# A change to a kernel

A Trainium2 kernel in Tile for eight cores. Each change is traced through the code before it is run; then its result is given, and at the end why.

## The inputs

From the reference program:

~~~python
kernel_name = 'mk_sandwich_d1_jaxref_r4_050e3d'
_drawn_inputs = setup_float32
def setup_float32(seed: int=0):
    np.random.seed(seed)
    _w = jnp.asarray
    def _L0_attn_setup():
        import jax, jax.numpy as jnp
        import numpy as np
        H = 1024
        D = H // 4
        key = jax.random.key(0)
        k1, k2, k3, k4, k5 = jax.random.split(key, 5)
        x = jax.random.normal(k1, (4, 1024, H), dtype=jnp.float32)
        s_in = 1.0 / np.sqrt(H)
        Wqkv = jax.random.normal(k2, (H, 3 * D), dtype=jnp.float32) * s_in
        bqkv = jax.random.normal(k3, (3 * D,), dtype=jnp.float32) * 0.01
        Wo = jax.random.normal(k4, (D, H), dtype=jnp.float32) * (1.0 / np.sqrt(D))
        bo = jax.random.normal(k5, (H,), dtype=jnp.float32) * 0.01
        return {'x': x, 'Wqkv': Wqkv, 'bqkv': bqkv, 'Wo': Wo, 'bo': bo}
    _L0_attn_in = _L0_attn_setup()
    def _L0_ffn_setup():
        import jax, jax.numpy as jnp
        import numpy as np
        D = 1024
        F = 2752
        B, S = (4, 512)
        key = jax.random.key(0)
        k_x, k_g, k_u, k_d = jax.random.split(key, 4)
        scale = 0.02
        return {'x': jax.random.normal(k_x, (B, S, D), dtype=jnp.float32), 'W_gate': jax.random.normal(k_g, (F, D), dtype=jnp.float32) * scale, 'W_up': jax.random.normal(k_u, (F, D), dtype=jnp.float32) * scale, 'W_down': jax.random.normal(k_d, (D, F), dtype=jnp.float32) * scale}
    _L0_ffn_in = _L0_ffn_setup()
    _d = {'L0_attn_x': _L0_attn_in['x'], 'L0_attn_Wqkv': _L0_attn_in['Wqkv'], 'L0_attn_bqkv': _L0_attn_in['bqkv'], 'L0_attn_Wo': _L0_attn_in['Wo'], 'L0_attn_bo': _L0_attn_in['bo'], 'L0_ffn_W_gate': _L0_ffn_in['W_gate'], 'L0_ffn_W_up': _L0_ffn_in['W_up'], 'L0_ffn_W_down': _L0_ffn_in['W_down']}
    _x0 = _d['L0_attn_x']
    _d['L0_attn_x'] = jax.random.normal(jax.random.fold_in(jax.random.key(0), 1), (1, 2048, 1024), dtype=_x0.dtype)
    del _x0
    return _d
def setup_float32(seed=0):
    import zlib
    import numpy as np
    out = dict(_drawn_inputs(seed))
    spreads = {}
    factors = {}
    for name, (base, spread) in spreads.items():
        noise = np.random.default_rng([zlib.crc32(name.encode()), seed]).standard_normal(out[name].shape)
        drawn = base * np.exp(spread * noise) if base else spread * noise
        out[name] = jnp.asarray(drawn.astype(out[name].dtype))
    for name, factor in factors.items():
        out[name] = (out[name] * factor).astype(out[name].dtype)
    return out
def setup_inputs():
    return {k: jnp.asarray(v).astype(jnp.bfloat16) for k, v in setup_float32(0).items()}
~~~

## The kernel

This version passes the check below.

~~~python
import contextlib
from concourse import mybir
from concourse.libnrt import get_dma_mask_from_physical, logical_to_physical_core_id
from concourse.libnrt import PhysicalAddress
from concourse.masks import make_identity
BF = mybir.dt.bfloat16
F32 = mybir.dt.float32
ACT = mybir.ActivationFunctionType
ALU = mybir.AluOpType
AX = mybir.AxisListType
CORES = ("core_a", "core_b", "hbm")
GROUP = [list(range(8))]
P = 128
NT = 22
CH = [0, 8, 14, 22]
D1 = 11
DW = 130
EPS = 1e-5
STEPS = [(0, 32), (32, 32), (64, 32), (96, 32)]
OUT_ENGINES = 8
def input_shard_spec():
    return {
        "L0_attn_x": (None, CORES, None),
        "L0_ffn_W_gate": (None, CORES),
        "L0_ffn_W_up": (None, CORES),
        "L0_ffn_W_down": (CORES, None),
    }
def route_to_first(arm):
    first = arm.logical - arm.logical % 8
    dst = logical_to_physical_core_id(first, arm.node_id_4 & 1, trn_type="TRN2")
    mask = get_dma_mask_from_physical(arm.pa.phys, dst)
    taken = [e for e in range(16) if mask >> e & 1][-OUT_ENGINES:]
    assert len(taken) == OUT_ENGINES
    pa = PhysicalAddress.from_phys(dst, node_id=arm.node_id_4)
    return pa, sum(1 << e for e in taken)
def kernel(tc, ins, outs):
    nc = tc.nc
    out = outs[0]
    x_in = ins["L0_attn_x"]
    wqkv_in, bqkv_in = ins["L0_attn_Wqkv"], ins["L0_attn_bqkv"]
    wo_in, bo_in = ins["L0_attn_Wo"], ins["L0_attn_bo"]
    wg_in, wu_in, wd_in = ins["L0_ffn_W_gate"], ins["L0_ffn_W_up"], ins["L0_ffn_W_down"]
    ET = mybir.EngineType
    def after(inst, earlier, why):
        tc.add_manual_dep(inst.ins, earlier.ins.name,
                          mybir.DependencyInfo(mybir.DependencyClass.Sync, mybir.DependencyReason.DATA), reason=why)
    es = contextlib.ExitStack()
    with es:
        keep = es.enter_context(tc.sbuf_pool(name="keep", bufs=1))
        natp = es.enter_context(tc.sbuf_pool(name="natp", bufs=1))
        ps_s = es.enter_context(tc.psum_pool(name="ps_s", bufs=4))
        ps_t = es.enter_context(tc.psum_pool(name="ps_t", bufs=2))
        ps_a = es.enter_context(tc.psum_pool(name="ps_a", bufs=2))
        ev_ug = keep.tile([P, 8, 2 * 2752], BF, name="ev_ug")
        ev_u, ev_g = ev_ug[:, :, 0:2752], ev_ug[:, :, 2816:5504]
        ev_d = keep.tile([P, 8, NT, DW], BF, name="ev_d")
        ev_k = keep.tile([P, 8, 2, 256], BF, name="ev_k")
        ev_v = keep.tile([P, 8, 2, 256], BF, name="ev_v")
        wt = keep.tile([P, 4, D1 * DW], BF, name="wt")
        wt1, wt2 = wt[:, 0:2, :], wt[:, 2:4, :]
        nat2 = keep.tile([P, 2752], BF, name="nat2")
        xb = keep.tile([P, 2, 1024], BF, name="xb")
        qt = keep.tile([P, 2, 256], BF, name="qt")
        vst = keep.tile([P, 2, 256], BF, tag="vst", name="vst")
        bo2 = keep.tile([P, 1024], BF, name="bo2")
        bv = keep.tile([P, 256], BF, tag="bv", name="bv")
        bqk_b = keep.tile([P, 4], BF, name="bqk_b")
        bqk = keep.tile([P, 4], F32, name="bqk")
        ident_mean = keep.tile([P, DW], BF, name="ident_mean")
        ident = ident_mean[:, 0:P]
        mhalf = keep.tile([P, 1], F32, name="mhalf")
        stats = keep.tile([P, 2, 12], F32, name="stats")
        mv = keep.tile([P, 2, 3, 2], F32, name="mv")
        rs = keep.tile([P, 2, 3, 1], F32, name="rs")
        mx = keep.tile([P, 2, 7], F32, name="mx")
        sm = keep.tile([P, 2, 8], F32, name="sm")
        epst = keep.tile([P, 1], F32, name="epst")
        hl = keep.tile([P, P], BF, name="hl")
        cv = keep.tile([P, 2, 4], F32, name="cv")
        wo = natp.tile([P, 2, 1024], BF, tag="wo", name="wo")
        nat0 = natp.tile([P, NT * P], BF, tag="n0", name="nat0")
        nat1 = natp.tile([P, CH[2] * P], BF, tag="n1", name="nat1")
        xn2T1 = natp.tile([P, 8, P], BF, name="xn2T1")
        xn = wt2[:, :, 0:1024]
        es.enter_context(tc.manual_schedule(engines={ET.PE, ET.Activation, ET.DVE, ET.Pool, ET.SP}))
        def flat(ap):
            return ap.rearrange("p a b -> p (a b)")
        def load_nat(dst, src, c, at=0):
            j0, j1 = CH[c], min(CH[c + 1], 21)
            done = nc.sync.dma_start(out=dst[:, (j0 - at) * P:(j1 - at) * P].rearrange("p (j d) -> p j d", j=j1 - j0),
                                     in_=src[0:2688, :].rearrange("(p j) d -> p j d", j=21)[:, j0:j1, :])
            if c == 2:
                nc.sync.dma_start(out=dst[0:64, (21 - at) * P:(22 - at) * P], in_=src[2688:2752, :])
            return done
        def ln_half(t, h, src, eps=None):
            nc.vector.bn_stats(stats[:, t, 6 * h:6 * h + 6], src)
            if h == 1 and isinstance(eps, float):
                nc.vector.tensor_scalar_add(stats[:, t, 2:3], stats[:, t, 2:3], eps)
            elif h == 1 and eps is not None:
                nc.vector.tensor_tensor(out=stats[:, t, 2:3], in0=stats[:, t, 2:3], in1=eps, op=ALU.add)
        def inv_sqrt(dst, src):
            nc.gpsimd.tensor_tensor(out=dst, in0=src, in1=mhalf[:], op=ALU.pow)
        def ln_finish(t, i, table=False):
            nc.vector.bn_aggr(mv[:, t, i, :], stats[:, t, :])
            if table:
                nc.scalar.activation(rs[:, t, i, :], mv[:, t, i, 1:2], ACT.Abs_reciprocal_sqrt, bias=epst[:])
                return
            inv_sqrt(rs[:, t, i, :], mv[:, t, i, 1:2])
        def transpose8(dst, src_blocks, copies, pool=ps_t, tag="pt"):
            n = len(src_blocks) // len(copies)
            pt = pool.tile([P, 8, P], BF, tag=tag, name="pt")
            for j, s in enumerate(src_blocks):
                nc.tensor.transpose(pt[:, j, :], s, ident)
            for i, copy in enumerate(copies):
                copy(dst[:, i * n:(i + 1) * n, :], pt[:, i * n:(i + 1) * n, :])
        coll = tc.collective(
            replica_groups=GROUP, shared_outs=[ev_k[:], ev_v[:], ev_ug[:], ev_d[:]], sems=12)
        def bcast(i, *pairs):
            inc = sum(cc.remote_dma_broadcast_einops(dst, src, remote_sem=cc.sems[i], repeat="R p f -> S p R f")
                      for dst, src in pairs)
            cc.wait_inc(cc.sems[i], inc, acquire=[dst for dst, _ in pairs])
        with tc.sbuf_pool(name="early", bufs=1) as ep:
            wqkv = ep.tile([P, 8, 768], BF, name="wqkv")
            xnT = ep.tile([P, 8, 256], BF, name="xnT")
            kst = ep.tile([P, 2, 256], BF, name="kst")
            wq_src = wqkv_in.rearrange("(k p) f -> p k f", p=P)
            def load_w(c):
                nc.sync.dma_start(out=wqkv[:, :, c * 256:(c + 1) * 256], in_=wq_src[:, :, c * 256:(c + 1) * 256])
            nc.gpsimd.memset(epst[:], EPS)
            nc.gpsimd.memset(bo2[:], 0.0)
            nc.gpsimd.memset(hl[:], 0.0)
            nc.gpsimd.memset(nat0[64:P, 21 * P:22 * P], 0.0)
            for t in range(2):
                for eng, hs in ((nc.sync, slice(0, 512)), (nc.scalar, slice(512, 1024))):
                    eng.dma_start(out=xb[:, t, hs], in_=x_in[0, t * P:(t + 1) * P, hs])
            nc.vector.memset(kst[:], 0.0)
            nc.scalar.activation(sm[:, 0, 0:1], epst[:], ACT.Abs_reciprocal_sqrt)
            load_nat(nat0, wg_in, 0)
            load_w(1)
            load_w(0)
            load_w(2)
            u_load = load_nat(nat1, wu_in, 0)
            load_nat(nat0, wg_in, 1)
            wo_load = nc.sync.dma_start(out=wo[:], in_=wo_in.rearrange("(k p) c -> p k c", p=P))
            load_nat(nat1, wu_in, 1)
            nc.scalar.dma_start(out=bqk_b[:], in_=bqkv_in[0:512].rearrange("(k p) -> p k", p=P))
            nc.scalar.dma_start(out=bv[:], in_=bqkv_in[512:768].unsqueeze(0).broadcast_to([P, 256]))
            for at in (0, 32):
                nc.scalar.dma_start(out=bo2[at:at + 2, :], in_=bo_in[:].unsqueeze(0).broadcast_to([2, 1024]))
            nc.vector.memset(wt1[:, :, CH[1] * P:], 0.0)
            warm = ps_s.tile([P, 512], F32, tag="s", name="warm")
            def warm_up(n):
                for i in range(n):
                    nc.tensor.matmul(warm[:], lhsT=kst[:, 0, 0:P], rhs=flat(kst[:]), start=True, stop=True)
            warm_up(9)
            make_identity(nc, ident)
            nc.gpsimd.memset(ident_mean[:, P:DW], -1.0 / 1024.0)
            nc.gpsimd.memset(mhalf[:], -0.5)
            cc = coll.__enter__()
            def gu_tiles(dst, natt, j0, j1, copy, pool=ps_t, tag="pt", at=0):
                pt = pool.tile([P, 8, P], BF, tag=tag, name="pt")
                for j in range(j0, j1):
                    nc.tensor.transpose(pt[:, j - j0, :], natt[:, (j - at) * P:(j - at + 1) * P], ident)
                n = min(j1 * P, 2752) - j0 * P
                copy(dst[:, 0:n], flat(pt[:])[:, 0:n])
            def gu_part(slot, natt, c, copy, pool=ps_t, tag="pt", at=0):
                gu_tiles(slot, natt, CH[c], CH[c + 1], copy, pool, tag, at)
            def gu_pair(slot, ev, c, part=slice(0, 8)):
                lo, hi = CH[c] + part.start, min(CH[c + 1], CH[c] + part.stop)
                w = min(hi * P, 2752) - lo * P
                return ev[:, :, lo * P:lo * P + w], slot[:, part.start * P:part.start * P + w]
            def gu_send(sem, *pairs):
                bcast(sem, *(gu_pair(*p) for p in pairs))
            pending = []
            gu_part(wt1[:, 0, :], nat0, 0, lambda *evac: pending.append(evac), ps_a, "acc")
            ln_half(0, 0, xb[:, 0, 0:512])
            ln_half(0, 1, xb[:, 0, 512:1024])
            ln_half(1, 0, xb[:, 1, 0:512])
            ln_finish(0, 0, table=True)
            ln_half(1, 1, xb[:, 1, 512:1024])
            ln_finish(1, 0, table=True)
            nc.gpsimd.tensor_copy(bqk[:], bqk_b[:])
            for t in range(2):
                nc.vector.tensor_scalar(out=xn[:, t, :], in0=xb[:, t, :], scalar1=mv[:, t, 0, 0:1],
                                        scalar2=rs[:, t, 0, :], op0=ALU.subtract, op1=ALU.mult)
            for t in range(2):
                both = [nc.scalar.copy, nc.vector.tensor_copy]
                for h, copy in enumerate(both[::-1] if t == 0 else both):
                    transpose8(xnT[:, 4 * h:4 * h + 4, t * P:(t + 1) * P],
                               [xn[:, t, k * P:(k + 1) * P] for k in range(4 * h, 4 * h + 4)], [copy],
                               *((ps_t, "pt") if t == 0 else (ps_s, "s")))
            nc.vector.tensor_copy(*pending.pop())
            for t in range(2):
                kps = ps_s.tile([P, 2, P], F32, tag="s", name="kps")
                for dh in range(2):
                    for k in range(8):
                        nc.tensor.matmul(kps[:, dh, :], lhsT=wqkv[:, k, 256 + dh * P:256 + (dh + 1) * P],
                                         rhs=xnT[:, k, t * P:(t + 1) * P], start=(k == 0), stop=(k == 7))
                for dh in range(2):
                    kdone = nc.scalar.activation(kst[:, t, dh * P:(dh + 1) * P], kps[:, dh, :], ACT.Identity,
                                                 bias=bqk[:, 2 + dh:3 + dh])
                bcast(t, (ev_k[:, :, t, :], kst[:, t, :]))
            after(u_load, kdone, "K first")
            for dh in range(2):
                qps = ps_s.tile([P, 256], F32, tag="s", name="qps")
                for k in range(8):
                    nc.tensor.matmul(qps[:], lhsT=wqkv[:, k, dh * P:(dh + 1) * P],
                                     rhs=xnT[:, k, :], start=(k == 0), stop=(k == 7))
                nc.scalar.activation(qt[:, dh, :], qps[:], ACT.Identity, bias=bqk[:, dh:dh + 1])
            nc.scalar.activation(sm[:, 0, 0:1], bqk[:, 0:1], ACT.Exp, scale=0.0)
            def value_rows(t):
                vps = ps_a.tile([P, 256], F32, tag="acc", name="vps")
                for k in range(8):
                    nc.tensor.matmul(vps[:], lhsT=xnT[:, k, t * P:(t + 1) * P],
                                     rhs=wqkv[:, k, 512:768], start=(k == 0), stop=(k == 7))
                vdone = nc.vector.tensor_tensor(out=vst[:, t, :], in0=vps[:], in1=bv[:], op=ALU.add)
                bcast(2 + t, (ev_v[:, :, t, :], vst[:, t, :]))
                return vdone
            value_rows(0)
            vdone = value_rows(1)
            after(load_nat(nat0, wg_in, 2), vdone, "V first")
            def one_bank():
                return ps_s.tile([P, 512], F32, tag="s", name="s")
            def scores(t, i):
                s = ps_a.tile([P, 512], F32, tag="acc", name="s") if (t == 1 and i < 2) else one_bank()
                for dh in range(2):
                    nc.tensor.matmul(s[:], lhsT=qt[:, dh, t * P:(t + 1) * P],
                                     rhs=ev_k[:, 2 * i:2 * i + 2, :, dh * P:(dh + 1) * P],
                                     start=(dh == 0), stop=(dh == 1))
                return s
            def row_max(t, i, s, parts="both"):
                if parts != "combine":
                    nc.vector.reduce_max(mx[:, t, i:i + 1], s[:], axis=AX.X)
                if parts == "reduce":
                    return
                if i == 1:
                    nc.vector.tensor_scalar(out=mx[:, t, 4:5], in0=mx[:, t, 0:1], scalar1=mx[:, t, 1:2],
                                            scalar2=-1.0 / 16.0, op0=ALU.max, op1=ALU.mult)
                elif i > 1:
                    nc.vector.scalar_tensor_tensor(out=mx[:, t, 8 - i:9 - i], in0=mx[:, t, i:i + 1], scalar=-1.0 / 16.0,
                                                   in1=mx[:, t, 4:5] if i == 2 else mx[:, t, 6:7],
                                                   op0=ALU.mult, op1=ALU.min)
            sA, prA, sB, prB = [], [], [], []
            for i in range(4):
                sA.append(scores(0, i))
                row_max(0, i, sA[i])
        lp = es.enter_context(tc.sbuf_pool(name="late", bufs=1, reuse_waits="tile"))
        prT = lp.tile([P, 16, P], BF, tag="prT", name="prT")
        oT = nat2[:, 0:256].rearrange("p (a b) -> p a b", b=P)
        denT = nat2[:, 256:384]
        att = [None, None]
        x2 = [None, None]
        def exps(t, c, s):
            pr = lp.tile([P, 1024], BF, tag="pr", bufs=2, name="pr")
            for b in range(2):
                i = 2 * c + b
                nc.scalar.activation(pr[:, b * 512:(b + 1) * 512], s[i][:], ACT.Exp, bias=mx[:, t, 4 + c:5 + c],
                                     scale=1.0 / 16.0, accum_out=sm[:, t, i:i + 1])
            return pr
        def rescale(t, pr):
            nc.vector.tensor_scalar_mul(pr[:], pr[:], sm[:, t, 4:5])
        def factor(t):
            nc.scalar.activation(sm[:, t, 4:5], mx[:, t, 4:5], ACT.Exp, bias=mx[:, t, 5:6], scale=-1.0)
        def filler(n, pool=ps_t, tag="pt"):
            pt = pool.tile([P, 512], F32, tag=tag, name="filler")
            for i in range(n):
                nc.tensor.matmul(pt[:], lhsT=qt[:, 0, 0:P], rhs=flat(qt[:]), start=True, stop=True)
        def prob_T(g, pr, copies, pool=ps_t, tag="pt"):
            transpose8(prT[:, 8 * g:8 * g + 8, :], [pr[:, j * P:(j + 1) * P] for j in range(8)], copies, pool, tag)
        def denominators(t):
            den, part = sm[:, t, 5:6], sm[:, t, 7:8]
            pool = nc.gpsimd
            pool.tensor_tensor(out=part, in0=sm[:, t, 2:3], in1=sm[:, t, 3:4], op=ALU.add)
            pool.tensor_tensor(out=den, in0=sm[:, t, 0:1], in1=sm[:, t, 1:2], op=ALU.add)
            pool.tensor_tensor(out=den, in0=den, in1=sm[:, t, 4:5], op=ALU.mult)
            pool.tensor_tensor(out=den, in0=den, in1=part, op=ALU.add)
        def denominators_bf16(t):
            den, pool = sm[:, t, 5:6], nc.gpsimd
            pool.tensor_copy(hl[:, 0:1], den)
            yield
            pool.tensor_tensor(out=hl[:, 1:2], in0=den, in1=hl[:, 0:1], op=ALU.subtract)
            yield
            pool.tensor_copy(hl[:, 32:34], hl[:, 0:2])
        def denominators_eps(t):
            den, part = sm[:, t, 5:6], sm[:, t, 7:8]
            pool = nc.gpsimd
            pool.tensor_tensor(out=part, in0=den, in1=den, op=ALU.mult)
            pool.tensor_scalar_mul(sm[:, t, 6:7], part, 1024.0 * EPS)
            pool.tensor_scalar_mul(part, part, -EPS)
        def den_row(t, copy, pool=ps_t, tag="pt"):
            dps = pool.tile([P, P], F32, tag=tag, name="dps")
            nc.tensor.matmul(dps[:], lhsT=hl[:], rhs=ident, start=True, stop=True)
            copy(denT, dps[:])
        def values(ops, copies, between, by_block=False):
            both = [(dh, kb) for dh in range(2) for kb in range(16)]
            if by_block:
                both.sort(key=lambda b: b[1])
            for i, (dh, kb) in enumerate(both):
                if i == 28:
                    between()
                nc.tensor.matmul(ops[dh], lhsT=ev_v[:, kb // 2, kb % 2, dh * P:(dh + 1) * P],
                                 rhs=prT[:, kb, :], start=(kb == 0), stop=(kb == 15))
                if kb == 15:
                    copies[dh](oT[:, dh, :], ops[dh])
        def project(z, between=lambda dh: None):
            for h in range(2):
                ks = slice(32 * h, 32 * h + 32)
                nc.tensor.matmul(z[h], lhsT=denT[ks], rhs=bo2[ks, h * 512:(h + 1) * 512], start=True, stop=False,
                                 tile_position=(32 * h, 0))
            for h in range(2):
                hs = slice(h * 512, (h + 1) * 512)
                for dh in range(2):
                    if h == 1:
                        between(dh)
                    nc.tensor.matmul(z[h], lhsT=oT[:, dh, :], rhs=wo[:, dh, hs], start=False, stop=(dh == 1))
            return z
        def norm_steps(t, z, side=iter(())):
            x2[t] = lp.tile([P, 1024], F32, name=f"x2_{t}")
            r1, mean1 = rs[:, t, 1, :], mv[:, t, 1, 0:1]
            pool = nc.gpsimd
            p0, p1, scale, var = (cv[:, t, i:i + 1] for i in range(4))
            pool.tensor_scalar_add(var, mv[:, t, 0, 1:2], 1.0 + EPS)
            next(side, None)
            for h in range(2):
                ln_half(t, h, z[h], eps=sm[:, t, 6:7])
                yield "moments"
            ln_finish(t, 1)
            pool.tensor_tensor(out=scale, in0=r1, in1=sm[:, t, 7:8], op=ALU.mult)
            next(side, None)
            pool.tensor_tensor(out=scale, in0=scale, in1=r1, op=ALU.mult)
            next(side, None)
            pool.tensor_tensor(out=var, in0=var, in1=scale, op=ALU.add)
            pool.tensor_scalar_mul(scale, r1, 2.0 / 1024.0)
            yield "normed"
            for h, p in ((0, p0), (1, p1)):
                hs = slice(h * 512, (h + 1) * 512)
                nc.vector.scalar_tensor_tensor(out=x2[t][:, hs], in0=z[h], scalar=mean1, in1=xb[:, t, hs],
                                               op0=ALU.subtract, op1=ALU.mult, accum_out=p)
                yield "products"
            nc.vector.tensor_tensor(out=p0, in0=p0, in1=p1, op=ALU.add)
            nc.vector.scalar_tensor_tensor(out=mv[:, t, 2, 0:1], in0=mean1, scalar=r1, in1=mv[:, t, 0, 0:1],
                                           op0=ALU.mult, op1=ALU.add)
            yield "cov"
            nc.vector.scalar_tensor_tensor(out=mv[:, t, 2, 1:2], in0=p0, scalar=scale, in1=var,
                                           op0=ALU.mult, op1=ALU.add)
            inv_sqrt(rs[:, t, 2, :], mv[:, t, 2, 1:2])
            yield "small"
            xn2 = lp.tile([P, 1024], BF, tag="pr", bufs=2, name="xn2")
            if t == 0:
                att[0] = lp.tile([P, 8, P], BF, name="xn2T0")
            else:
                att[1] = xn2T1
            for h in range(2):
                hs = slice(h * 512, (h + 1) * 512)
                nc.vector.scalar_tensor_tensor(out=x2[t][:, hs], in0=z[h], scalar=r1,
                                               in1=xb[:, t, hs], op0=ALU.mult, op1=ALU.add)
                if h == 0:
                    nc.vector.tensor_scalar(out=mx[:, t, 1:2], in0=mv[:, t, 2, 0:1], scalar1=rs[:, t, 2, :],
                                            scalar2=-1.0, op0=ALU.mult, op1=ALU.mult)
                yield "residual"
                if h == 0:
                    nc.scalar.activation(xn2[:, hs], x2[t][:, hs], ACT.Identity, bias=mx[:, t, 1:2],
                                         scale=rs[:, t, 2, :])
            nc.vector.tensor_scalar(out=xn2[:, hs], in0=x2[t][:, hs], scalar1=mv[:, t, 2, 0:1],
                                    scalar2=rs[:, t, 2, :], op0=ALU.subtract, op1=ALU.mult)
            yield "applied"
            for h in range(2):
                transpose8(att[t][:, 4 * h:4 * h + 4, :], [xn2[:, k * P:(k + 1) * P] for k in range(4 * h, 4 * h + 4)],
                           [nc.scalar.copy if (t, h) == (1, 0) else nc.vector.tensor_copy])
                if (t, h) == (0, 0):
                    yield "half transposed"
            nc.vector.tensor_scalar(out=mx[:, t, 0:1], in0=mv[:, t, 1, 0:1], scalar1=rs[:, t, 1, :],
                                    scalar2=-1.0, op0=ALU.mult, op1=ALU.mult)
            yield "transposed"
            nc.scalar.activation(x2[t][:], x2[t][:], ACT.Identity, bias=mx[:, t, 0:1])
            yield "shifted"
        prA.append(exps(0, 0, sA))
        factor(0)
        prA.append(exps(0, 1, sA))
        gu_part(wt1[:, 1, :], nat1, 0, nc.vector.tensor_copy)
        gu_send(4, (wt1[:, 1, :], ev_u, 0, slice(0, 4)), (wt1[:, 0, :], ev_g, 0))
        gu_send(5, (wt1[:, 1, :], ev_u, 0, slice(4, 8)))
        for i in range(4):
            sB.append(scores(1, i))
        rescale(0, prA[0])
        row_max(1, 0, sB[0])
        for h, copy in ((0, nc.vector.tensor_copy), (1, nc.scalar.copy)):
            transpose8(prT[:, 4 * h:4 * h + 4, :], [prA[0][:, j * P:(j + 1) * P] for j in range(4 * h, 4 * h + 4)], [copy])
        row_max(1, 1, sB[1], "reduce")
        prob_T(1, prA[1], [nc.vector.tensor_copy], ps_s, "s")
        row_max(1, 1, sB[1], "combine")
        prB.append(exps(1, 0, sB))
        denominators(0)
        list(denominators_bf16(0))
        denominators_eps(0)
        row_max(1, 2, sB[2])
        row_max(1, 3, sB[3], "reduce")
        values([ps_t.tile([P, P], F32, tag="pt", name="ops")[:], one_bank()[:, 0:P]],
               [nc.vector.tensor_copy, nc.scalar.copy],
               lambda: den_row(0, nc.scalar.copy), by_block=True)
        row_max(1, 3, sB[3], "combine")
        factor(1)
        gu_part(wt2[:, 0, :], nat0, 1, nc.vector.tensor_copy, ps_a, "acc")
        third = nat1[:, 0:1024]
        gu_tiles(third[:, 0:512], nat0, 14, 18, lambda *evac: pending.append(evac), ps_a, "acc")
        rescale(1, prB[0])
        prB.append(exps(1, 1, sB))
        nc.scalar.copy(*pending.pop())
        denominators(1)
        zA = project([ps_t.tile([P, 512], F32, tag="pt", name="z")[:] for _ in range(2)])
        prob_T(0, prB[0], [nc.scalar.copy] * 2, ps_a, "acc")
        chain0 = norm_steps(0, zA, denominators_bf16(1))
        def run(chain, to):
            while next(chain, to) != to:
                pass
        run(chain0, "normed")
        prob_T(1, prB[1], [nc.scalar.copy] * 2, ps_s, "s")
        gu_part(wt2[:, 1, :], nat1, 1, nc.scalar.copy, ps_a, "acc")
        run(chain0, "products")
        run(chain0, "products")
        run(chain0, "cov")
        run(chain0, "small")
        for sem, part in ((6, slice(0, 4)), (7, slice(4, 6))):
            gu_send(sem, (wt2[:, 0, :], ev_g, 1, part), (wt2[:, 1, :], ev_u, 1, part))
        denominators_eps(1)
        opsB = [one_bank()[:, 0:P] for _ in range(2)]
        values(opsB, [nc.scalar.copy, nc.scalar.copy], lambda: den_row(1, nc.scalar.copy, ps_a, "acc"), by_block=True)
        gu_tiles(third[:, 512:960], nat0, 18, 22, lambda *evac: pending.append(evac), ps_a, "acc")
        run(chain0, "applied")
        nc.scalar.copy(*pending.pop())
        zB = project([one_bank()[:] for _ in range(2)], lambda dh: run(chain0, ("half transposed", "transposed")[dh]))
        chain1 = norm_steps(1, zB)
        bcast(8, (ev_g[:, :, 14 * P:21 * P], third[:, 0:7 * P]), (ev_ug[:, :, 2752:2816], third[:, 7 * P:960]))
        last = natp.tile([P, 1024], BF, tag="wo", name="last")
        nc.vector.memset(last[64:P, (21 - CH[2]) * P:], 0.0)
        def last_loads(behind):
            first = load_nat(last, wu_in, 2, at=CH[2])
            after(first, behind, "second chunk first")
            nc.sync.dma_start(out=nat2[:, 0:2752], in_=wd_in[:, :])
        tail = keep.tile([P, P + 32], F32, tag="vst", name="tail")
        fold, mean_d = tail[:, 0:P], tail[:, P + 8:P + 8 + NT]
        rows = STEPS[0][1]
        same = fold.rearrange("p (b c) -> p b c", c=rows)
        ht = natp.tile([P, NT * P], BF, tag="n0", name="ht")
        n1b = natp.tile([P, CH[2] * P], BF, tag="n1", name="n1b")
        def hid(t, j):
            return n1b[:, j * P:(j + 1) * P] if t == 1 and j < CH[2] else ht[:, j * P:(j + 1) * P]
        def gate_up(t, jp):
            gu = ps_a.tile([P, 4, P], F32, tag="acc", name="gu")
            gate, up = gu[:, 0:2, :], gu[:, 2:4, :]
            order = [(m, jj, k) for m in range(2) for jj in range(2) for k in range(8)]
            if (t, jp) == (0, 0):
                up = ps_s.tile([P, 4, P], F32, tag="s", name="up")[:, 0:2, :]
                order.sort(key=lambda o: (o[1], o[2] // 4))
            if jp == 20:
                order = [o for o in order if o[0:2] != (1, 1)]
            for m, jj, k in order:
                f0 = (jp + jj) * P
                ev = ev_ug if jp + jj == 21 else (ev_g, ev_u)[m]
                nc.tensor.matmul((gate, up)[m][:, jj, :], lhsT=ev[:, k, f0:f0 + P],
                                 rhs=att[t][:, k, :], start=(k == 0), stop=(k == 7))
            th = lp.tile([P, 2, P], F32, tag="th", bufs=2, name="th")
            src = n1b if t == 1 and jp < CH[2] else ht
            dst = src[:, jp * P:(jp + 2) * P].rearrange("p (a b) -> p a b", b=P)
            begun = nc.scalar.activation(th[:], gate, ACT.Tanh, scale=0.5)
            if jp == 20:
                low, up_last = slice(64, P), zy[:, 0, 0:P]
                nc.scalar.copy(up_last[low], gate[0:64, 1, :])
            nc.vector.scalar_tensor_tensor(out=th[:], in0=th[:], scalar=1.0, in1=gate,
                                           op0=ALU.add, op1=ALU.mult)
            if jp == 20:
                nc.vector.tensor_tensor(out=dst[:, 0, :], in0=th[:, 0, :], in1=up[:, 0, :], op=ALU.mult)
                nc.vector.tensor_tensor(out=dst[low, 1, :], in0=th[low, 1, :], in1=up_last[low], op=ALU.mult)
            else:
                nc.vector.tensor_tensor(out=dst, in0=th[:], in1=up, op=ALU.mult)
            return begun
        def d_part(c, part):
            lo, hi = (0, D1) if c == 0 else (D1, NT)
            slot = wt2[:, c, :].rearrange("p (t d) -> p t d", d=DW)
            if c == part == 1:
                nc.vector.memset(slot[0:64, 10, :], 0.0)
            split = lo + (9 if c == 0 else 6)
            for j0 in range(split if part else lo, hi if part else split, 3):
                j1 = min(j0 + 3, hi)
                pt = ps_s.tile([P, 3, DW], F32, tag="s", name="pt")
                for j in range(j0, j1):
                    src = nat2[:, 2624:2752] if j == 21 else \
                        nat2[:, 0:2688].rearrange("d (p j) -> d j p", j=21)[:, j, :]
                    nc.tensor.matmul(pt[:, j - j0, 0:P + 1], lhsT=src, rhs=ident_mean[:, 0:P + 1], start=True, stop=True)
                full = min(j1, 21) - j0
                for ps, t0, t1 in ((slice(0, P), 0, full), (slice(64, P), full, j1 - j0)):
                    if t0 < t1:
                        to = slot[ps, j0 - lo + t0:j0 - lo + t1, :]
                        if (j0 - lo) % 2:
                            nc.vector.tensor_scalar_mul(to[:, :, 0:P + 1], pt[ps, t0:t1, 0:P + 1], 0.5)
                        else:
                            nc.scalar.mul(to[:, :, 0:P + 1], pt[ps, t0:t1, 0:P + 1], 0.5)
                        nc.vector.scalar_tensor_tensor(out=to[:, :, P + 1:DW], in0=pt[ps, t0:t1, P:P + 1], scalar=0.5,
                                                       in1=to[:, :, P:P + 1], op0=ALU.mult, op1=ALU.subtract)
            if part:
                bcast(10 + c, (ev_d[:, :, lo:hi, :].rearrange("p r t d -> p r (t d)"), wt2[:, c, :]))
        def mean_of(c):
            lo, hi = (0, D1) if c == 0 else (D1, NT)
            nc.vector.tensor_reduce(out=mean_d[:, lo:hi], in_=ev_d[:, :, lo:hi, P:DW].rearrange("p r t e -> p t r e"),
                                    op=ALU.add, axis=AX.XY)
        def centered(lo, hi, first=None):
            def go():
                if first is not None:
                    mean_of(first)
                for j in range(lo, hi):
                    w = ev_d[:, :, j, 0:P]
                    if j % 3 == 2:
                        nc.scalar.activation(w, w, ACT.Identity, bias=mean_d[:, j:j + 1])
                    else:
                        nc.vector.tensor_scalar_add(w, w, mean_d[:, j:j + 1])
            return go
        def down(t):
            y = [ps_s.tile([P, 512], F32, tag="s", name="y") for _ in range(2)]
            for lo, hi in ((0, D1), (D1, NT)):
                for h in range(2):
                    for j in range(lo, hi):
                        nc.tensor.matmul(y[h][:], lhsT=hid(t, j),
                                         rhs=ev_d[:, 4 * h:4 * h + 4, j, 0:P], start=(j == 0), stop=(j == NT - 1))
            for h in range(2):
                ln_half(t, h, y[h][:], eps=1024.0 * EPS)
            return y
        lands = [ev.rearrange("p r a b -> p r (a b)") for ev in (ev_k, ev_v)]
        lands_b = [flat(wt1)[:, 0:2048], flat(wt2)[:, 0:2048], nat2[:, 0:2048], flat(xb[:])]
        lands_b = [land.rearrange("p (r c) -> p r c", r=8) for land in lands_b]
        zy = lp.tile([P, 4, 256], F32, tag="prT", name="zy")
        def to_first(parts):
            for arm in tc.SwitchCoreId([ET.Pool], n=256):
                pa, mask = route_to_first(arm)
                rank = arm.logical % 8
                for sem, land, src in parts:
                    co.remote_dma(land[:, rank], src, remote_sem=sem, pid=pa.pnc, routing_id=pa.rid,
                                  dma_engine_mask=mask)
                if rank == 0:
                    for sem, land, _ in parts:
                        co.wait_inc(sem, 8 * OUT_ENGINES, acquire=[land])
        out_coll = tc.collective(replica_groups=GROUP, shared_outs=[ev_k[:], ev_v[:], wt[:], nat2[:], xb[:]],
                                 sems=6, alternate_barrier_sems=True)
        def finish_steps(y):
            ln_finish(0, 0)
            nc.vector.tensor_scalar_mul(mx[:, 0, 1:2], mv[:, 0, 0, 0:1], -1.0)
            yield
            for q in range(4):
                nc.scalar.activation(zy[:, q, :], y[q // 2][:, (q % 2) * 256:(q % 2 + 1) * 256], ACT.Identity,
                                     bias=mx[:, 0, 1:2])
            yield
            yo = lp.tile([P, 1024], BF, tag="pr", bufs=2, name="yo")
            orow = out[0].rearrange("(r t p) d -> t p r d", r=8, t=2)[0]
            for q in range(4):
                qs = slice(q * 256, (q + 1) * 256)
                nc.vector.scalar_tensor_tensor(out=yo[:, qs], in0=zy[:, q, :], scalar=rs[:, 0, 0, :],
                                               in1=x2[0][:, qs], op0=ALU.mult, op1=ALU.add)
                if q % 2:
                    yield
            to_first([(co.sems[h], lands[h], yo[:, h * 512:(h + 1) * 512]) for h in range(2)])
            for h in range(2):
                nc.sync.dma_start(out=orow[:, :, h * 512:(h + 1) * 512], in_=lands[h])
            yield
        def residual_in_steps():
            x2s = natp.tile([P, 1024], F32, tag="wo", name="x2s")
            for r0, n in STEPS:
                w, at = n * 8, r0 * 8
                for g in range(P // n):
                    nc.sync.dma_start(out=x2s[g * n:(g + 1) * n, at:at + w], in_=x2[1][r0:r0 + n, g * w:(g + 1) * w])
            return x2s
        def down_in_steps(x2s):
            yo = lp.tile([P, 1024], BF, tag="pr", bufs=2, name="yo")
            orow = out[0].rearrange("(k t r) c -> t r k c", k=8, t=2)[1]
            nc.scalar.activation(tail[:, P:P + 1], epst[:], ACT.Abs_reciprocal_sqrt)
            def multiply(step, y, j0, j1):
                r0, n = STEPS[step]
                w = n * 8
                for j in range(j0, j1):
                    for g in range(P // n):
                        lo = g * w // P
                        nc.tensor.matmul(y[g * n:(g + 1) * n, 0:w], lhsT=hid(1, j)[:, r0:r0 + n],
                                         rhs=ev_d[:, lo:lo + w // P, j, 0:P], start=(j == 0), stop=(j == NT - 1),
                                         tile_position=(0, g * n))
            def two_bf(step):
                return bqk_b[:, 2 * (step % 2):2 * (step % 2) + 2]
            def squares(step, y):
                at, w = STEPS[step][0] * 8, STEPS[step][1] * 8
                nc.scalar.activation(flat(zy[:])[:, at:at + w], y[:, 0:w], ACT.Square,
                                     accum_out=tail[:, P + 2 * step:P + 2 * step + 1])
                if step < len(STEPS) - 1:
                    m, hi_lo = tail[:, P + 2 * step:P + 2 * step + 1], two_bf(step)
                    nc.vector.tensor_copy(hi_lo[:, 0:1], m)
                    nc.vector.tensor_tensor(out=hi_lo[:, 1:2], in0=m, in1=hi_lo[:, 0:1], op=ALU.subtract)
            def folded(dst, by, src):
                for at in range(0, P, 32):
                    nc.tensor.matmul(dst[at:at + 32], lhsT=by[:, at:at + 32], rhs=src, start=True, stop=True,
                                     tile_position=(0, at))
            def norm(step, y):
                r0, n = STEPS[step]
                at, w = r0 * 8, n * 8
                m = tail[:, P + 2 * step:P + 2 * step + 1]
                r = tail[:, P + 2 * step + 1:P + 2 * step + 2]
                var = ps_t.tile([P, 2], F32, tag="pt", name="var")
                if step < len(STEPS) - 1:
                    folded(var[:], fold_bf, two_bf(step))
                    nc.vector.tensor_copy(m, var[:, 0:1])
                    nc.vector.tensor_tensor(out=r, in0=m, in1=var[:, 1:2], op=ALU.add)
                    var = r
                else:
                    folded(var[:, 0:1], fold, m)
                nc.scalar.activation(r, var[:, 0:1], ACT.Abs_reciprocal_sqrt, bias=epst[:])
                parts = [slice(c, c + 256) for c in range(at, at + w, 256)]
                for c in parts:
                    made = nc.vector.scalar_tensor_tensor(out=yo[:, c], in0=y[:, c.start - at:c.stop - at], scalar=r, in1=x2s[:, c],
                                                   op0=ALU.mult, op1=ALU.add)
                    i = c.start // 256
                    to_first([(co.sems[2 + i], lands_b[i], yo[:, c])])
                return made
            def store(step, behind=None):
                r0, n = STEPS[step]
                at, w = r0 * 8, n * 8
                for c in range(at, at + w, 256):
                    for g in range(P // n):
                        done = nc.sync.dma_start(out=orow[r0:r0 + n, :, g * w + c - at:g * w + c - at + 256],
                                                 in_=lands_b[c // 256][g * n:(g + 1) * n])
                        if behind is not None:
                            after(done, behind, "send first")
                            behind = None
            last = None
            for step in range(len(STEPS)):
                y = ps_s.tile([P, 512], F32, tag="s", name="y")
                cut = 10
                if last is not None:
                    multiply(step, y, 0, cut)
                    norm(step - 1, last)
                    if step < len(STEPS) - 1:
                        store(step - 1)
                    multiply(step, y, cut, NT)
                else:
                    multiply(step, y, 0, NT)
                squares(step, y)
                last = y
            made = norm(len(STEPS) - 1, last)
            store(len(STEPS) - 2, made)
            store(len(STEPS) - 1)
        def gate_up_chunk(t, c, between=()):
            between = list(between)
            for jp in range(CH[c], CH[c + 1], 2):
                begun = gate_up(t, jp)
                if (t, jp) == (0, 0):
                    last_loads(begun)
                if between:
                    between.pop(0)()
            for rest in between:
                rest()
        def steps(chain, n):
            def go():
                for _ in range(n):
                    next(chain, None)
            return go
        def both(a, b):
            def go():
                a()
                b()
            return go
        def third_u():
            gu_part(wt1[:, 1, :], last, 2, nc.scalar.copy, ps_s, "s", at=CH[2])
            gu_send(9, (wt1[:, 1, :], ev_u, 2))
        gate_up_chunk(0, 0, [steps(chain1, 2)] * 2 + [steps(chain1, 3), steps(chain1, 1)])
        gate_up_chunk(0, 1, [steps(chain1, 1), steps(chain1, 1),
                             both(both(steps(chain1, 1), third_u), lambda: d_part(0, 0))])
        gate_up_chunk(1, 0, [both(both(steps(chain0, 9), steps(chain1, 9)), lambda: d_part(0, 1)),
                             lambda: d_part(1, 0), lambda: d_part(1, 1)])
        gate_up_chunk(1, 1)
        for g in range(P // rows):
            ps = slice(g * rows, (g + 1) * rows)
            nc.gpsimd.tensor_scalar_mul(same[ps], ident[ps, ps].unsqueeze(1).broadcast_to([rows, P // rows, rows]),
                                        1.0 / 1024.0)
        fold_bf = hl
        nc.gpsimd.tensor_copy(fold_bf[:], fold)
        nc.gpsimd.memset(ht[0:64, 21 * P:], 0.0)
        coll.__exit__(None, None, None)
        gate_up_chunk(0, 2, [centered(0, 3, 0), centered(3, 6), centered(6, 9), centered(9, D1)])
        centered(D1, NT, 1)()
        x2s = residual_in_steps()
        co = out_coll.__enter__()
        fin0 = finish_steps(down(0))
        next(fin0)
        gate_up_chunk(1, 2, [steps(fin0, 1), steps(fin0, 1), steps(fin0, 9)])
        down_in_steps(x2s)
        out_coll.__exit__(None, None, None)
~~~

## The check

Each version is built for the chip and then run in the instruction-level simulator with its race detector on. The run must end, and the outputs must be finite and agree with the reference within bounds. A version can fail by a data race, a semaphore race, a deadlock, NaN or inf, wrong values, a read of memory that it has not written, or a refusal by the build. The simulator fills memory that was never written with NaN and refuses most reads of bytes that still belong to an earlier tile. Tile gives a tile its slot at its first write; tiles of one tag take their slots in the order in which the code first writes them, while other ready work may be reordered; a deadlock over slots is found when the kernel is built. The race detector takes semaphore waits and drains, with what follows from them, as order. Queue order serves between TensorE's matmuls and transposes, except in the row-tile case below; on another engine it does not order a compute instruction's write after an earlier compute instruction's read, whatever the distance. It also counts as data races, when nothing orders them, two engines on one PSUM bank and 32-partition quadrant, reads included; two matmuls from different row tiles of one tiling mode into one bank and quadrant; and two Pool instructions in which different Q7 cores both read or both write the same 16 partitions, the cores being counted from each operand's start partition. A wait on an engine's compute instruction covers its earlier compute instructions. Most reads of SBUF or PSUM bytes last written under another tensor's name are refused, padding included.

## Change 1, to the kernel above

~~~diff
--- before.py
+++ after.py
@@ -145,8 +145,8 @@
             load_nat(nat1, wu_in, 1)
             nc.scalar.dma_start(out=bqk_b[:], in_=bqkv_in[0:512].rearrange("(k p) -> p k", p=P))
             nc.scalar.dma_start(out=bv[:], in_=bqkv_in[512:768].unsqueeze(0).broadcast_to([P, 256]))
-            for at in (0, 32):
-                nc.scalar.dma_start(out=bo2[at:at + 2, :], in_=bo_in[:].unsqueeze(0).broadcast_to([2, 1024]))
+            for at in range(0, P, 32):
+                nc.sync.dma_start(out=bo2[at:at + 2, :], in_=bo_in[:].unsqueeze(0).broadcast_to([2, 1024]))
             nc.vector.memset(wt1[:, :, CH[1] * P:], 0.0)
             warm = ps_s.tile([P, 512], F32, tag="s", name="warm")
             def warm_up(n):
@@ -280,7 +280,8 @@
             yield
             pool.tensor_tensor(out=hl[:, 1:2], in0=den, in1=hl[:, 0:1], op=ALU.subtract)
             yield
-            pool.tensor_copy(hl[:, 32:34], hl[:, 0:2])
+            pool.tensor_copy(hl[:, 32:P].rearrange("p (g c) -> p g c", c=32)[:, :, 0:2],
+                             hl[:, 0:2].unsqueeze(1).broadcast_to([P, 3, 2]))
         def denominators_eps(t):
             den, part = sm[:, t, 5:6], sm[:, t, 7:8]
             pool = nc.gpsimd
@@ -303,16 +304,18 @@
                 if kb == 15:
                     copies[dh](oT[:, dh, :], ops[dh])
         def project(z, between=lambda dh: None):
+            quarters = [z[q // 2][:, q % 2 * 256:q % 2 * 256 + 256] for q in range(4)]
+            for q in (0, 2, 1, 3):
+                ks = slice(32 * q, 32 * q + 32)
+                nc.tensor.matmul(quarters[q], lhsT=denT[ks], rhs=bo2[ks, q * 256:(q + 1) * 256], start=True, stop=False,
+                                 tile_position=(32 * q, 0))
             for h in range(2):
-                ks = slice(32 * h, 32 * h + 32)
-                nc.tensor.matmul(z[h], lhsT=denT[ks], rhs=bo2[ks, h * 512:(h + 1) * 512], start=True, stop=False,
-                                 tile_position=(32 * h, 0))
-            for h in range(2):
-                hs = slice(h * 512, (h + 1) * 512)
                 for dh in range(2):
                     if h == 1:
                         between(dh)
-                    nc.tensor.matmul(z[h], lhsT=oT[:, dh, :], rhs=wo[:, dh, hs], start=False, stop=(dh == 1))
+                    for q in (2 * h, 2 * h + 1):
+                        nc.tensor.matmul(quarters[q], lhsT=oT[:, dh, :], rhs=wo[:, dh, q * 256:(q + 1) * 256],
+                                         start=False, stop=(dh == 1))
             return z
         def norm_steps(t, z, side=iter(())):
             x2[t] = lp.tile([P, 1024], F32, name=f"x2_{t}")
~~~

### Trace

**Step 1. The diff by hunk.**
- Hunk 1: the load of `bo2` goes from two row pairs (0, 32) on the ScalarE queue to four row pairs (0, 32, 64, 96) on the SP queue. Same tile, no new tag.
- Hunk 2: the last copy of `denominators_bf16` writes columns 32:34, 64:66 and 96:98 of `hl` in place of 32:34 only.
- Hunk 3: `project` splits the two 512-column halves into four 256-column quarters. It touches the banks of `z[0]` and `z[1]`, `denT`, `bo2`, `oT` and `wo`, with `tile_position=(32 * q, 0)`.

**Step 2. The bo2 load.** `range(0, P, 32)` gives at = 0, 32, 64, 96, so rows 0:2, 32:34, 64:66 and 96:98 are written, each with the whole 1024-column bias. The other rows hold the zeros of `nc.gpsimd.memset(bo2[:], 0.0)`, which is traced earlier on the same tile.

Does the move to SP make a cycle? On SP the loads now stand behind `u_load`, which `after(u_load, kdone, "K first")` holds until the K evacuation. `kdone` needs `bqk`, which comes from `bqk_b`, and that load stays on the ScalarE queue. It also needs `wqkv` chunk 1 and `x`, both issued on SP before `u_load`, or on ScalarE. The second `load_nat(nat0, wg_in, 1)` writes columns 8*128 to 14*128, disjoint from chunk 0. Nothing before `kdone` reads `bo2`; its first reader is `project`, so no cycle forms.

The next held SP load, `load_nat(nat0, wg_in, 2)`, waits on `vdone`, which does not need `bo2` either. The hunk costs issue time on SP.

**Step 3. The hl copy.** `hl[:, 32:P]` has 96 columns; with c=32 it becomes [128, 3, 32], and the slice 0:2 gives [128, 3, 2]. The source `hl[:, 0:2].unsqueeze(1).broadcast_to([P, 3, 2])` has the same shape.

First group: columns 32, 33. Middle: 64, 65. Last: 96, 97. The source columns 0, 1 do not overlap them. Both operands are bf16 in SBUF and start at partition 0, so each Q7 core reads and writes its own 16 partitions. Columns 0 and 1 were made by the two preceding Pool instructions on the same tile, and Tile puts waits on dependences it tracks. The remaining columns are zero from the memset.

For t=1 the copy comes from the `side` iterator at a later `next(side, None)`. Three calls occur in `norm_steps` before "normed": the first runs to the first yield, the second to the second, and the third runs the copy. All three are reached by `run(chain0, "normed")`, before `den_row(1, ...)`. The copy is sound.

**Step 4. denT.** `nc.tensor.matmul(dps[:], lhsT=hl[:], rhs=ident, ...)` yields row m = column m of `hl`. Rows 0, 1, 32, 33, 64, 65, 96 and 97 of `denT` therefore hold high and low parts of the denominator, and the rest are zero. Each strip `denT[ks]` times `bo2[ks, ...]` gives (high + low) * bo, once. The operands carry the right numbers for all four strips.

**Step 5. Shapes in project.** `q % 2 * 256` parses as (q % 2) * 256. Quarters: 0 = `z[0][:, 0:256]`, 1 = `z[0][:, 256:512]`, 2 = `z[1][:, 0:256]`, 3 = `z[1][:, 256:512]`. The columns of `bo2` and `wo`, q*256 to q*256+256, match. Row starts 0, 32, 64 and 96 equal the operands' start partitions, as the Trainium skill's TensorE page requires of tile positions. Each output is 1 KiB per partition, within one bank. No refusal is visible.

**Step 6. Can two row tiles meet in one bank?** Every z is a [P, 512] F32 tile: 2048 bytes, exactly one bank. The loop issues q = 0, 2, 1, 3:
- q=0: row tile 0, bank of z[0], partitions 0-127, columns 0:256, start=True.
- q=2: row tile 64, bank of z[1], columns 0:256, start=True.
- q=1: row tile 32, bank of z[0], columns 256:512, start=True.
- q=3: row tile 96, bank of z[1], columns 256:512, start=True.

q=0 and q=1 write the same bank and all four quadrants from different row tiles of one tiling mode (32 rows by 128 columns). Does disjointness of columns help? The check counts bank and quadrant, not address, so it does not. Does q=2 between them order them? It is a TensorE instruction in another bank, with no semaphore wait on q=0. Does a wait come from elsewhere? q=1 needs `denT`, which q=0 already waited for, and `bo2`, loaded long before; neither follows from the end of q=0.

The order between them is queue order alone, and the Trainium skill's PSUM page says that different row tiles may not access one bank at the same time and that software must synchronise them. The removed code had row tile 0 in z[0] and row tile 32 in z[1], a bank each, so the pair is new. q=2 and q=3 repeat it in z[1]. This is a race in `zA` and again in `zB`.

**Step 7. Do the values survive anyway?** q=0 with start=True sets bits for columns 0:256 of z[0]. q=1 with start=True clears the whole 2 KiB bank's bits in all four quadrants, since its output covers 128 partitions, then sets only columns 256:512. The data of columns 0:256 stay with the bits clear.

Next, for h=0, dh=0, q=0 the `oT` matmul has start=False: it finds clear bits and overwrites. The bias of columns 0:256 is lost. For q=1 the bits are set and the sum is right. In z[1], q=3 likewise wipes q=2's bits, so columns 512:768 lose their bias. The second trip, dh=1, accumulates correctly on what stands. Half of `bo` is missing from the normalised row; the bias is drawn at 0.01, so the output shifts, with the size against the bound unknown. All bytes are finite.

**Step 8. The rest of project.** `between(dh)` still runs twice under h == 1, so `run(chain0, ("half transposed", "transposed")[dh])` advances as before. The full-array matmuls finish z[0] before z[1], and readers of z come afterwards on VectorE under Tile's waits. Nothing further turns up here.

**Step 9. Weighing.** The DMA move, the `hl` copy and the shapes hold. Two faults stand: row tiles 0 and 32 (and 64 and 96) writing one bank and quadrant with queue order only, present on every schedule and met at the first `project`; and the second start=True clearing the first quarter's bits. The forecast is a PSUM data race reported at `zA`, with wrong values behind it.

Verdict before the run: it fails with a data race (chance of passing: 3 in 100).

### Result

The version failed with a data race.

~~~text
concourse.bass_interp.WorkerRaceCondition: Worker process crashed during simulation: 1 (exit code 1), 2 (exit code 1), 3 (exit code 1), 4 (exit code 1), 5 (exit code 1), 6 (exit code 1), 7 (exit code 1), 8 (exit code 1)
Worker 1 raised bass_rust.PsumBankConflict: PSUM bank conflict (core 0): PE WRITE(z_485) and the earlier PE WRITE(z_485) both use PSUM bank 4, partitions 0-31, and nothing orders them: the earlier instruction is PE instruction #362 and engine PE is only synchronized with PE instructions through #338. PSUM collision: two Tensor Engine matmuls from different row tiles (stationary operands at SBUF partitions 0 and 32, tiling mode 32x128) write the same PSUM bank quadrant (partitions 0-127 and 0-127) without ordering. The PE array runs different row tiles of one tiling mode concurrently; on trn2 t [cut]
Prior Instruction I-487 :  PE Matmult wait:S[DMAHW6_88]>=32 out=[dt.float32@z_485_set:[[512, 128], [1, 256]]] in=[dt.bfloat16@bo2_118_set:[[1024, 32], [1, 256]], dt.bfloat16@nat2_114_set+256:[[2752, 32], [1, 128]]] start_tensor_calc=True stop_tensor_calc=False tile_size=(32, 128) tile_position=(0, 0) ldweights=False  layer=timed_kernel
Current Instruction I-489 :  PE Matmult wait:S[DMAHW7_88]>=32 out=[dt.float32@z_485_set+256:[[512, 128], [1, 256]]] in=[dt.bfloat16@bo2_118_set+33024:[[1024, 32], [1, 256]], dt.bfloat16@nat2_114_set+88320:[[2752, 32], [1, 128]]] start_tensor_calc=True stop_tensor_calc=False tile_size=(32, 128) tile_position=(32, 0) ldweights=False  layer=timed_kernel
Prior Instruction Traceback:
File "kernel.py", line 413, in kernel
zA = project([ps_t.tile([P, 512], F32, tag="pt", name="z")[:] for _ in range(2)])
File "kernel.py", line 310, in project
nc.tensor.matmul(quarters[q], lhsT=denT[ks], rhs=bo2[ks, q * 256:(q + 1) * 256], start=True, stop=False,
Fi
~~~

## Trying a fix

Steps 6 and 7 found both faults. The message's prior I-487 is q=0 at `tile_position=(0, 0)` and its current I-489 is q=1 at (32, 0), offset 256 of `z_485`: PSUM bank 4, partitions 0-127 twice. A repair can give each row tile its own bank quadrants, which also confines each `start=True`.

~~~diff
--- before.py
+++ after.py
@@ -308,6 +308,7 @@
             for q in (0, 2, 1, 3):
                 ks = slice(32 * q, 32 * q + 32)
-                nc.tensor.matmul(quarters[q], lhsT=denT[ks], rhs=bo2[ks, q * 256:(q + 1) * 256], start=True, stop=False,
-                                 tile_position=(32 * q, 0))
+                h, c0 = q // 2, q % 2 * 64
+                nc.tensor.matmul(z[h][c0:c0 + 64], lhsT=denT[ks, c0:c0 + 64], rhs=bo2[ks, h * 512:(h + 1) * 512],
+                                 start=True, stop=False, tile_position=(32 * q, c0))
             for h in range(2):
                 for dh in range(2):
~~~

Strips 0 and 32 now write partitions 0-63 and 64-127 of z[0], and strips 64 and 96 do the same in z[1]. No quadrant sees two row tiles, and each start clears only bits that its own 512 columns set again, so the bias survives the quartered `wo` matmuls. No bank is added. The new risks are the 32x64 tile size, which no printed line uses, and one accumulation crossing two starts. Passing is likely. Chance of passing: 82 in 100.

The patched version stopped with an error in the simulator.

~~~text
concourse.bass_interp.WorkerFailure: Worker process crashed during simulation: 1 (exit code 1), 2 (exit code 1), 3 (exit code 1), 4 (exit code 1), 5 (exit code 1), 7 (exit code 1)
Worker 1 raised RuntimeError: I-494: start=False matmul into z_485 outside an open accumulation group in that PSUM bank (none started, already stopped, or the data belongs to another group): missing start=True?
(The other workers' errors are in this exception's `raised`, and on stderr.)
~~~

### A second try, on top of the first

The row-tile conflict is gone, and a second fault that it hid now shows. With I-487 still the first bias matmul, likely since the count is unchanged, the four bias matmuls are I-487 to I-490. The `wo` matmuls for h=0 are then I-491 and I-492 for dh=0, and I-493 and I-494 for dh=1. I-493 writes `quarters[0]` with `stop=(dh == 1)` true and closes the group of `z_485`'s bank. I-494 then adds to `quarters[1]` of the same bank with `start=False`, the message's "already stopped". The quarter loop over `wo`, which the change added, sets it off, and h=1 repeats it. A repair can use one stop per bank, after its last add. One 512-column matmul per dh serves.

~~~diff
--- before.py
+++ after.py
@@ -305,5 +305,4 @@
                     copies[dh](oT[:, dh, :], ops[dh])
         def project(z, between=lambda dh: None):
-            quarters = [z[q // 2][:, q % 2 * 256:q % 2 * 256 + 256] for q in range(4)]
             for q in (0, 2, 1, 3):
                 ks = slice(32 * q, 32 * q + 32)
@@ -315,7 +314,6 @@
                     if h == 1:
                         between(dh)
-                    for q in (2 * h, 2 * h + 1):
-                        nc.tensor.matmul(quarters[q], lhsT=oT[:, dh, :], rhs=wo[:, dh, q * 256:(q + 1) * 256],
-                                         start=False, stop=(dh == 1))
+                    nc.tensor.matmul(z[h], lhsT=oT[:, dh, :], rhs=wo[:, dh, h * 512:(h + 1) * 512],
+                                     start=False, stop=(dh == 1))
             return z
         def norm_steps(t, z, side=iter(())):
~~~

Each bank now gets two bias starts on disjoint partition halves, then two full 512-column adds, the second of which stops the group. The four row tiles of the change stay, and the 32x64 tiles have already run without complaint as far as I-494. What remains open is whether a full-height stop closes both halves, and whether anything later in the kernel, or in the second `project`, objects. Values should agree, so passing is likely. Chance of passing: 91 in 100.

The patched version passed the check.

The pass confirms four row tiles on disjoint bank quadrants, in both calls of `project`; it was not run on a chip. The patch cures the race and the cleared bits, and adds no order. It gives up the quartered `wo` matmuls; whether a stop on the odd quarter alone would also have passed was not run. On a chip the patch rests on the quadrants: the vendor's guide quoted on the PSUM page keeps different row tiles out of one bank at the same time without naming quadrants, while the collisions measured there were in one bank and quadrant. I-494 broke the simulator's group rule alone: by the PSUM page a stop changes no bits. The `hl` copy and the `bo2` loads passed only together with the rest.

## Why change 1 failed

The deciding rule is that of the Trainium skill's PSUM page: different row tiles of one tiling mode may not write one bank and quadrant at once, and software must order them; disjoint columns do not help. The removed code was safe because the slice `ks` at `32 * h` with the output `z[h]` paired each row tile with a z, and so a bank, of its own.

The same page gives the rule of the cleared bits: a start clears its whole bank on the quadrants that it writes. Starts on disjoint quadrants therefore leave each other alone.

The second refusal has another rule. By default the simulator holds an accumulation group open in a bank, on the quadrants that it writes, from its start to its stop, and refuses a `start=False` matmul on those quadrants that comes after the stop with no new start. The removed code stopped each bank once, with its last matmul.

The PSUM page measured error 1004 for such pairs of row tiles at four or more fp32 columns per matmul, so a chip would be harmed whenever the two overlap, likely here with 256 columns each (not run). The early stop is different: on hardware it has no observable effect.

The trace in hindsight. The forecast was right, and step 6 decided it. No output of the failing version was compared, so step 7's loss of half the bias was not run; it follows from the zero-region rule, and in the patched version the two starts of a bank lie in different quadrants. Step 7 rightly left the size against the bound open. The trace did not look at `stop`: the `wo` quarters of one bank each carried one, which the first try's run brought out. Step 8 was therefore wrong that nothing further turns up in the rest of `project`, and step 9 wrong to count two faults and to expect wrong values next behind the race: in the simulator the group rule comes before any comparison of outputs. The `bo2` load of step 2 and the `hl` copy of step 3 stand in the patched version, which passed.

To carry over. When a change gives matmuls more row tiles, map each output to its PSUM bank and quadrants: two row tiles of one tiling mode in one bank and quadrant need an order beyond the queue, and a second `start=True` there also clears the first group's bits. When it splits an accumulation by columns inside a bank, check too that no `start=False` add comes after a stop in that bank without a new start between.
